# A change to a kernel

A Trainium2 kernel in raw Bass. Each change is traced through the code before it is run; then its result is given, and at the end why.

## The inputs

The reference program's inputs, by name, type and shape:

~~~text
x: float32 [32, 128, 128]
ctx_1024: float32 [32, 128, 128]
L0_attn_wq: float32 [16, 128, 8]
L0_attn_bq: float32 [16, 1, 8]
L0_attn_wk: float32 [16, 128, 8]
L0_attn_bk: float32 [16, 1, 8]
L0_attn_wv: float32 [16, 128, 8]
L0_attn_bv: float32 [16, 1, 8]
L0_attn_wo: float32 [128, 128]
L0_attn_bo: float32 [128]
L0_xattn_Wk: float32 [8, 8]
L0_xattn_Wq: float32 [8, 8]
L0_xattn_Wv: float32 [8, 8]
L0_xattn_Wo: float32 [128, 128]
L0_ffn_W1: float32 [512, 128]
L0_ffn_b1: float32 [512]
L0_ffn_W2: float32 [128, 512]
L0_ffn_b2: float32 [128]
~~~

## The kernel

This version passes the check below. Parts that the changes do not touch are left out, as marked.

~~~python
import struct
from contextlib import ExitStack
import concourse.bass as bass
from concourse import mybir
F32 = mybir.dt.float32
F16 = mybir.dt.float16
BF16 = mybir.dt.bfloat16
ALU = mybir.AluOpType
ACT = mybir.ActivationFunctionType
AXX = mybir.AxisListType.X
AX2 = mybir.AxisListType.XY
RMAX = bass.bass_isa.ReduceOp.max
B, S, D, H, E = 32, 128, 128, 16, 8
FF = 512
HALVES = 2
HH = H // HALVES
HQ = 4
PAIR = 2 * S
PAIRS = B // 2
# ... lines 20 to 23 left out
GROUPS_HALF = GROUPS // HALVES
GROUP_ROWS = 32
MAX_AT = GROUP_ROWS - 1
ROW_STEP = 4
MROW = 256.0
MROW_PAIR = struct.unpack("<f", struct.pack("<HH", 0x5C00, 0x5C00))[0]
Q_PARTS = (0, 0, 1)
K_PARTS = (0, 1, 0)
MAGIC = 12582912.0
NAMES = ("sq", "sk", "cq", "ck")
# ... lines 34 to 38 left out
RNG, TOP, SC, INV, ZR, ZU, ZP, LO, HI, OUT, ROUT, EOUT = range(12)
# ... lines 40 to 43 left out
LEAD_PAIRS = 5
ORDER = [("S", i) for i in range(LEAD_PAIRS)]
for _i in range(PAIRS - LEAD_PAIRS):
    ORDER += [("C", _i), ("S", LEAD_PAIRS + _i)]
ORDER += [("C", _i) for _i in range(PAIRS - LEAD_PAIRS, PAIRS)]
RING = 4
# ... lines 50 to 59 stand in the diff
class Task:
    def __init__(self, kind, m, pos):
        self.kind, self.m, self.pos = kind, m, pos
# ... lines 63 to 68 stand in the diff
    @property
    def k(self):
        return "sk" if self.kind == "S" else "ck"
SEQ = [Task(kind, 2 * i + half, 2 * at + half) for at, (kind, i) in enumerate(ORDER) for half in range(2)]
S_POS = {t.m: t.pos for t in SEQ if t.kind == "S"}
C_POS = {t.m: t.pos for t in SEQ if t.kind == "C"}
S_FIRST = {S_POS[2 * i]: i for i in range(PAIRS)}
# ... lines 76 to 85 stand in the diff
def decoder_layer(nc, xT, xN, cT, cN, wq, wk, wv, bq, bk, bv, woT_u, bo, Wk, Wq, Wv, woT_x,
                  w1T, b1, w2T, b2, out):
    with ExitStack() as ctx:
        def sb(name, shape, dt=F32):
            return ctx.enter_context(nc.sbuf_tensor(name, shape, dt))
        def sem(name):
            return ctx.enter_context(nc.semaphore(name))
        ident, ident_b = sb("ident", [128, 128]), sb("ident_b", [128, 128], BF16)
        head_mask = sb("head_mask", [128, H, E])
        wq_sb, wk_sb, wv_sb = sb("wq_sb", [128, D]), sb("wk_sb", [128, D]), sb("wv_sb", [128, D])
        wq_g, wk_g = sb("wq_g", [128, D]), sb("wk_g", [128, D])
        bqk_row, one_cell, bqk_sb = sb("bqk_row", [1, 2, D]), sb("one_cell", [1, 1]), sb("bqk_sb", [128, 2])
        bv_sb = sb("bv_sb", [128, 1])
        bv_wide = sb("bv_wide", [128, 128])
        wo_self, wo_cross, wo_raw = sb("wo_self", [128, D]), sb("wo_cross", [128, D]), sb("wo_raw", [128, D])
# ... lines 101 to 105 left out
        eps_col, magic_col = sb("eps_col", [128, 1]), sb("magic_col", [128, 1])
        minus_half = sb("minus_half", [128, 1])
        w1_sb, w2_sb = sb("w1_sb", [128, FF]), sb("w2_sb", [128, FF])
        w1_q, w2_q = sb("w1_q", [128, FF], BF16), sb("w2_q", [128, FF], BF16)
        w_abs, ones_2 = sb("w_abs", [128, 2]), sb("ones_2", [2, 128])
        w_top, w_top_diag = sb("w_top", [2, 1]), sb("w_top_diag", [2, 2])
# ... lines 112 to 115 left out
        xT_in = [sb(f"xT_in{i}", [128, PAIR]) for i in range(LOADS)]
# ... lines 117 to 119 left out
        x_bias = [sb(f"x_bias{i}", [128, 2, D]) for i in range(RING)]
        q_full, k_full, ck_full = sb("q_full", [128, PAIR]), sb("k_full", [128, PAIR]), sb("ck_full", [128, PAIR])
        cq_full = [sb(f"cq_full{i}", [128, PAIR]) for i in range(RING)]
        parts = {n: sb(f"parts_{n}", [128, 2, PAIR], F16) for n in NAMES}
# ... lines 124 to 126 left out
        stack = {n: [w.bitcast(F16).rearrange("r (a t) -> r a t", a=HQ) for w in stack_words[n]] for n in NAMES}
        x1_all = arena_q[:, 0:B * D].rearrange("p (b d) -> p b d", b=B)
        v_words = {"S": arena_q[:, B * D:2 * B * D], "C": arena_h[:, RING * 4 * words:RING * 4 * words + B * D]}
        v_tile = H * 32
        def v_aug(kind, ring, half):
            at = (2 * ring + half) * v_tile
            return v_words[kind][:, at:at + v_tile].rearrange("p (h c) -> p h c", h=H)
        def v_places(words_, i, first, count):
            return words_.rearrange("p (b i j c) -> p b i j c", i=2, j=4, c=32)[:, :, i, :, first:first + count]
        def v_pair(kind, ring):
            return v_words[kind][:, 2 * ring * v_tile:2 * (ring + 1) * v_tile]
# ... lines 138 to 150 stand in the diff
        hq = arena_q[:, :].bitcast(BF16).rearrange("p (c t) -> p c t", c=NHC)
        xqT = sb("xqT", [128, B * S], BF16)
        x_magic = [sb(f"x_magic{i}", [128, CH]) for i in range(2)]
        x_int = [sb(f"x_int{i}", [128, CH], BF16) for i in range(2)]
        ext = [sb(f"ext{i}", [128, 2]) for i in range(2)]
# ... lines 156 to 162 left out
        ps = ctx.enter_context(nc.psum_tensor("ps", [128, 8 * 512], F32))
        def bank(i, n=1):
# ... lines 165 to 167 left out
        ps_u = bank(4)
        ps_t = bank(5)
        ps_x = bank(6)
        ps_o = bank(7)
# ... lines 172 to 174 left out
        s_xT = [sem(f"xT_landed{i}") for i in range(LOADS)]
# ... lines 176 to 178 left out
        s_stack = {n: [sem(f"stack_{n}{i}_landed") for i in range(RING)] for n in NAMES}
        s_maxrow = [sem(f"max_row_landed{i}") for i in range(2)]
        s_out = [sem(f"out_stored{i}") for i in range(4)]
        b_turned, b_ready = sem("bq_bk_turned"), sem("bq_bk_ready")
        wg_ready, cleared, c_cleared = sem("group_weights_ready"), sem("self_stacks_cleared"), sem("cross_stacks_cleared")
        masks, columns, v_ready = sem("masks_ready"), sem("columns_ready"), sem("v_tiles_ready")
        mask_step, v_zeroed = sem("mask_step"), sem("v_zeroed")
        v0_zeroed, v0_ready = sem("first_v_zeroed"), sem("first_v_ready")
        blks, pe_setup, folded = sem("blocks_ready"), sem("setup_products_done"), sem("folded_weights_ready")
        w_ready, w_step, dve_step = sem("w_abs_ready"), sem("w_quant_step"), sem("dve_step")
        p1, p2, pv = sem("scores_done"), sem("shifted_done"), sem("pv_done")
        mt, tu, ta, oo, tx = (sem("max_turned"), sem("u_turned"), sem("att_turned"), sem("o_done"),
                              sem("x1_turned"))
        pqk, pvv, pck = sem("qk_projected"), sem("v_projected"), sem("ck_projected")
        mx, rs, an, yy, bs, ag = (sem("max_done"), sem("recip_done"), sem("att_done"), sem("y_done"),
                                  sem("stats_done"), sem("mean_var_done"))
        ve, rq, xn = sem("var_eps_done"), sem("rstd_done"), sem("x_new_done")
        ex, mte, ue, tae, txe = (sem("exp_done"), sem("max_rows_out"), sem("u_out"), sem("attT_out"),
                                 sem("cq_full_out"))
        eqk, evv, eck = sem("qk_full_out"), sem("v_out"), sem("ck_full_out")
        split_hi = {n: sem(f"split_hi_{n}") for n in NAMES}
        split_done = {n: sem(f"split_{n}") for n in NAMES}
        xb, vc, mm = sem("x_bias_done"), sem("v_ctx_done"), sem("min_max_done")
# ... lines 202 to 204 left out
        w_turned, w_diag, w_shared = sem("w_abs_turned"), sem("w_abs_diagonal"), sem("w_abs_shared")
# ... lines 206 to 219 left out
        def by_group(tile):
            return tile.rearrange("p (e g a) -> p g e a", g=GROUPS, a=HQ)
        def in_groups(tile):
            return tile.rearrange("p (g e a) -> p g e a", g=GROUPS, a=HQ)
        def need(eng, semaphore, count):
            if count > 0:
                eng.wait_ge(semaphore, count)
        def landed(i, ring, each=16):
            return (i // ring + 1) * each
# ... lines 229 to 236 left out
        def _(sp):
# ... lines 238 to 276 left out
            def ffn_loads():
                sp.dma_start(w1_sb[:, :], w1T).then_inc(w_ffn, 16)
# ... lines 279 to 282 left out
            def slot(k):
                nxt = task(k + 1)
                self_fill, cross_fill = S_FIRST.get(k + FILL_AT), C_FIRST.get(k + FILL_AT)
                if self_fill is not None:
                    if self_fill < RING:
                        sp.wait_ge(cleared, 1 if self_fill == 0 else 2)
# ... lines 289 to 292 left out
                if cross_fill is not None:
# ... lines 294 to 296 left out
                    fill("ck", K_PARTS, cross_fill)
                if nxt is not None:
                    sp.wait_ge(mte, nxt.pos + 1)
                    sp.dma_start(stack[nxt.q][nxt.ring][MAX_AT::GROUP_ROWS, :, nxt.half * S:nxt.half * S + S],
                                 max_rows[nxt.par][:, :]).then_inc(s_maxrow[nxt.par], 16)
                if self_fill is not None and self_fill > 0:
# ... lines 303 to 313 stand in the diff
            for g in range(NG):
                if g < NG - 1:
                    sp.wait_ge(f_za, g + 1)
                else:
                    sp.wait_ge(f_zd, 1)
# ... lines 319 to 322 left out
        def _(pool):
# ... lines 324 to 329 left out
            pool.memset(magic_col[:, :], MAGIC).then_inc(columns, 1)
# ... lines 331 to 335 left out
            pool.affine_select(out=head_mask[:, :, :], in_=head_mask[:, :, :], compare_op=ALU.is_ge, fill=0.0,
                               base=0, pattern=[[-E, H], [0, E]], channel_multiplier=1).then_inc(mask_step, 1)
# ... lines 338 to 340 left out
            def v_ones(words_):
                for i in range(2):
                    last = pool.memset(v_places(words_, i, 16 * i + E, E), 1.0)
                last.then_inc(v_ready, 1)
            rest = v_words["S"][:, 2 * v_tile:]
# ... lines 346 to 348 left out
            def blocks():
# ... lines 350 to 355 left out
                for b in range(2):
                    for i in range(2):
                        pool.tensor_tensor(places[:, b, i, :, :], small_w[:, 2, :].unsqueeze(1).broadcast_to([128, 4, E]),
                                           masked[:, b, i, :, :], ALU.mult)
                pool.wait_ge(w_out, 16 * 3)
                pool.tensor_tensor(bv_wide[:, :], bv_sb[:, 0:1].broadcast_to([128, 128]),
                                   zero_col[:, 0:1].broadcast_to([128, 128]), ALU.add).then_inc(blks, 1)
            def cross_ring(r):
                pool.memset(v_pair("C", r), 0.0).then_inc(v_zeroed, 1)
                pool.memset(stack_words["ck"][r], MROW_PAIR)
                pool.memset(stack_words["cq"][r], 0.0).then_inc(c_cleared, 1)
# ... lines 367 to 386 stand in the diff
                    if i == 0:
# ... lines 388 to 394 stand in the diff
                if i is not None:
                    pool.wait_ge(s_cN[i % LOADS], landed(i, LOADS))
                    if i >= RING:
                        pool.wait_ge(pv, 2 * C_POS[2 * (i - RING) + 1] + 2)
                    src = cN_in[i % LOADS][:, :, :].rearrange("p h (b i j e) -> p (h b) i j e", b=2, i=2, j=4)
                    for col in range(2):
                        dst = v_places(v_pair("C", i % RING), col, 16 * col, E)
                        last = pool.tensor_tensor(dst, src[:, :, col, :, :],
# ... lines 403 to 409 stand in the diff
                i = C_FIRST.get(k + CK_AT)
                if i is not None:
                    pool.wait_ge(eck, i + 1)
                    split(pool, "ck", ck_full[:, :], i)
# ... lines 414 to 418 left out
            def x2_bias(c):
                t = x2_all[:, c * 8:(c + 1) * 8, :]
                pool.tensor_tensor(t, t, b2_wide[:, :].unsqueeze(1).broadcast_to([128, 8, D]),
                                   ALU.add).then_inc(f_b, 1)
# ... lines 423 to 425 left out
            for g in range(NG):
# ... lines 427 to 431 left out
                pool.tensor_tensor(r[:, 0, :], mv[:, :, 1], qs[1][:, EOUT:EOUT + 1].broadcast_to([128, 4]), ALU.add).then_inc(f_ve, 1)
                pool.tensor_tensor(r[:, 3, :], mv[:, :, 0], minus_col[:, 0:1].broadcast_to([128, 4]), ALU.mult)
                pool.wait_ge(f_ve, g + 1)
                pool.tensor_tensor(r[:, 1, :], r[:, 0, :], minus_half[:, 0:1].broadcast_to([128, 4]), ALU.pow).then_inc(f_rx, 1)
                pool.wait_ge(f_rx, g + 1)
                pool.tensor_tensor(r[:, 2, :], r[:, 3, :], r[:, 1, :], ALU.mult).then_inc(f_sh, 1)
        @block.scalar
        def _(act):
# ... lines 440 to 481 stand in the diff
                    act.activation(probs[1][:, :], ps_s2, ACT.Exp, scale=SCALE).then_inc(ex, 1)
# ... lines 483 to 516 stand in the diff
                if c >= 2:
                    act.wait_ge(f_xi, c - 1)
                act.activation(x_magic[c % 2][:, :], x2_all[:, c * 8:(c + 1) * 8, :].rearrange("p b d -> p (b d)"),
                               ACT.Identity, bias=magic_col[:, :], scale=qs[0][:, INV:INV + 1]).then_inc(f_xm, 1)
            def xqT_out(c):
                act.wait_ge(f_xt, c + 1)
                act.copy(xqT[:, c * CH:(c + 1) * CH], bank(c % 2).bitcast(BF16)).then_inc(f_xo, 1)
# ... lines 524 to 528 left out
            for u in range(NU):
                c, hc = divmod(u, NHC)
                act.wait_ge(f_h, u + 1)
                act.activation(hT[:, hc, c * CH:(c + 1) * CH], bank(2 + 2 * (u % 3), 2), ACT.Gelu,
                               bias=b1_sb[:, hc:hc + 1], scale=qs[0][:, OUT:OUT + 1]).then_inc(f_g, 1)
# ... lines 534 to 559 left out
        def _(dve):
# ... lines 561 to 580 left out
            def folded_weights():
# ... lines 582 to 584 left out
                dve.tensor_copy(wo_cross[:, :], ps_t[:, 2 * D:3 * D]).then_inc(folded, 1)
            def weight_extremes():
                dve.wait_ge(w_ffn, 16 * 4)
                for j, w in enumerate((w1_sb, w2_sb)):
                    dve.tensor_reduce(w_abs[:, j:j + 1], w[:, :], AXX, ALU.max, apply_absolute_value=True).then_inc(w_ready, 1)
# ... lines 590 to 594 left out
            def weight_top():
                dve.wait_ge(w_turned, 1)
                own_step(dve.tensor_reduce(w_top[:, :], ps_t[0:2, 2 * S:3 * S], AXX, ALU.max))
                dve.tensor_scalar(w_top_diag[:, :], ident[0:2, 0:2], w_top[:, 0:1], None, ALU.mult).then_inc(w_diag, 1)
            def weight_scale():
                dve.wait_ge(w_shared, 1)
                own_step(dve.tensor_scalar(w_scale[:, :], ps_t[:, 3 * S:3 * S + 2], 1.0 / 127.0, 1e-8, ALU.mult, ALU.max))
            def weight_ints():
                for j, (w, q) in enumerate(((w1_sb, w1_q), (w2_sb, w2_q))):
                    dve.wait_ge(w_magic, j + 1)
                    dve.tensor_scalar(q[:, :], low_words(w[:, :]), -127.0, 127.0, ALU.max, ALU.min).then_inc(w_ints, 1)
            def x2_extremes(i):
                first, count = EXT_AT[i]
                rows = x2_all[:, first:first + count, :]
                dve.wait_ge(xn, C_POS[first + count - 1] + 1)
# ... lines 610 to 616 stand in the diff
                    dve.wait_ge(p1, 2 * b.pos + (half + 1))
                    if half == 0:
                        need(dve, mt, b.pos - 1)
                    dve.tensor_reduce(neg_max[b.par][:, HH * half:HH * half + HH],
                                      ps_s1.rearrange("p (h k) -> p h k", h=HH), AXX, ALU.max,
                                      negate=True).then_inc(mx, 1)
                if k == -5:
# ... lines 624 to 645 stand in the diff
                    weight_top()
                maximum(1)
                if k == 1:
                    weight_extremes()
# ... lines 650 to 669 stand in the diff
                    x2_extremes(i)
            over_slots(slot)
            step = [0]
            def own(ins):
# ... lines 674 to 676 left out
            def shared_extremes(i):
                dve.wait_ge(f_et, i + 1)
                own(dve.tensor_reduce(top[i][:, :], ps_ext[0:2, 0:128], AXX, ALU.max))
                dve.tensor_scalar(top_diag[i][:, :], ident[0:2, 0:2], top[i][:, 0:1], None, ALU.mult).then_inc(f_top, 1)
# ... lines 681 to 766 left out
            for b in range(4):
                last = dve.tensor_scalar(out_order(y_out[g % 4][:, b, :]),
                                         bank(g)[:, b * D:(b + 1) * D].rearrange("p (e h) -> p e h", h=H),
                                         o_mv[g % 4][:, b, 0:1], o_root[g % 4][:, 1, b:b + 1], ALU.subtract, ALU.mult)
            last.then_inc(f_zd, 1)
        @block.tensor
        def _(pe):
            pe.wait_ge(columns, 1)
            pe.wait_ge(w_b, 32)
            for j in range(2):
                last = pe.matmul(ps_t[:, j:j + 1], bqk_row[0:1, j, :], one_cell[0:1, 0:1], start=True, stop=True,
                                 skip_group_check=True)
            last.then_inc(b_turned, 1)
            def setup_products():
                pe.wait_ge(blks, 1)
                pe.wait_ge(b_ready, 1)
                pe.matmul(ps_t[:, 0:D], bv_wide[:, :], wo_self[:, :], start=True, stop=True, skip_group_check=True)
                pe.matmul(ps_t[:, D:2 * D], blk_k[:, :], blk_q[:, :].rearrange("p (g a e) -> p g e a", g=GROUPS, a=HQ),
                          start=True, stop=True, skip_group_check=True)
# ... lines 786 to 793 stand in the diff
                def scores(half):
                    s, s_half = (z, 1) if half == 0 else (a, 0)
                    if b is not None:
                        if half == 0 and b.half == 0:
                            for n in (b.q, b.k):
                                pe.wait_ge(s_stack[n][b.ring], landed(b.pair, RING, 16 * NTERM))
                        need(pe, mx, 2 * b.pos + half)
                    if s is not None:
                        if s_half == 0:
                            pe.wait_ge(s_maxrow[s.par], 16 * (s.pos // 2 + 1))
                        need(pe, ex, 2 * s.pos + s_half)
                    for j in range(HQ):
                        for g in range(GROUPS_HALF):
                            at = (HQ * g + j) * S
                            last = j == HQ - 1 and g == GROUPS_HALF - 1
                            if b is not None:
                                q, kk = operands(b)
# ... lines 811 to 815 left out
                            if s is not None:
                                q, kk = operands(s)
                                r = GROUP_ROWS * (GROUPS_HALF * s_half + g)
                                ins = pe.matmul(ps_s2[:, at:at + S], kk[r:r + GROUP_ROWS, j, :], q[r:r + GROUP_ROWS, j, :],
                                                start=True, stop=True, skip_group_check=True)
                                if last:
                                    ins.then_inc(p2, 1)
                def product(half):
                    if z is None:
# ... lines 825 to 831 stand in the diff
                            pe.wait_ge(vc, z.pair + 1)
# ... lines 833 to 856 stand in the diff
                        pe.wait_ge(eqk, 2 * vv + 2)
                        for half in range(2):
                            last = pe.matmul(ps_o[:, half * D:(half + 1) * D], xT_in[vv % LOADS][:, half * S:(half + 1) * S],
# ... lines 860 to 920 stand in the diff
                if c >= 2:
                    pe.wait_ge(f_xo, c - 1)
                for b in range(8):
                    last = pe.transpose(bank(c % 2).bitcast(BF16)[:, b * S:(b + 1) * S],
                                        x_int[c % 2][:, b * S:(b + 1) * S], ident_b[:, :])
                last.then_inc(f_xt, 1)
            def share_extremes(i):
                pe.wait_ge(f_ext, i + 1)
                pe.transpose(ps_ext[0:2, 0:128], ext[i][:, :], ident[:, :]).then_inc(f_et, 1)
                pe.wait_ge(f_top, i + 1)
                pe.matmul(ps_ext[:, 128:130], ones_2[:, :], top_diag[i][:, :], start=True, stop=True,
                          skip_group_check=True).then_inc(f_all, 1)
# ... lines 933 to 936 left out
            for u in range(NU):
# ... lines 938 to 941 left out
                for i in range(2):
                    last = pe.matmul(bank(2 + 2 * (u % 3) + i), w1_q[:, hc * 128:(hc + 1) * 128],
# ... lines 944 to 1009 left out
~~~

## The check

Each version is built for the chip and then run in the instruction-level simulator with its race detector on. The run must end, and the outputs must be finite and agree with the reference within bounds. A version can fail by a data race, a semaphore race, a deadlock, NaN or inf, wrong values, a read of memory that it has not written, or a refusal by the build. The simulator fills memory that was never written with NaN and refuses most reads of bytes that still belong to an earlier tile.

## Change 1, to the kernel above

~~~diff
--- before.py
+++ after.py
@@ -50,10 +50,9 @@
 LOADS = 2
 TASKS = 2 * B
 FIRST_SLOT, LAST_SLOT = -5, TASKS + 3
-QK_AT, V_AT, CK_AT, FILL_AT, VC_AT, BIAS_AT = 5, 4, 5, 4, 3, -1
-XT_AT, XN_AT, CT_AT, CN_AT = 7, 3, 8, 6
+Q_AT, K_AT, V_AT, CK_AT, FILL_AT, VC_AT, BIAS_AT = 6, 5, 4, 5, 4, 3, -1
+XT_AT, XT_LEAD_AT, XN_AT, CT_AT, CN_AT = 8, 7, 3, 8, 6
 CROSS_RING_AT = (1, 3, 5, 7)
-LEAD_SLOTS = 2
 EXT_AT = [(4 * i, 4) for i in range(B // 4 - 1)] + [(B - 4, 2), (B - 2, 2)]
 NEXT = len(EXT_AT)
 EXT_SLOTS = {TASKS - 2: (0, 1), TASKS - 1: (2, 3), TASKS: (4, 5), TASKS + 1: (6,), TASKS + 2: (7,)}
@@ -63,6 +62,8 @@
         self.pair, self.half = divmod(m, 2)
         self.ring = self.pair % RING
         self.par = pos % 2
+        self.at = pos // 2
+        self.lane = self.at % 2
     @property
     def q(self):
         return "sq" if self.kind == "S" else "cq"
@@ -76,10 +77,25 @@
 C_FIRST = {C_POS[2 * i]: i for i in range(PAIRS)}
 def task(k):
     return SEQ[k] if 0 <= k < TASKS else None
-def tasks_to(k):
-    return min(max(k + 1, 0), TASKS)
-def s_to(k):
-    return sum(p <= k for p in S_POS.values())
+def whole(k):
+    t = task(k)
+    return t if t is not None and t.half == 1 else None
+def pairs_to(k):
+    return min(max(k + 1, 0), TASKS) // 2
+def s_pairs_to(k):
+    return sum(S_POS[2 * i + 1] <= k for i in range(PAIRS))
+def q_pair(k):
+    i = S_FIRST.get(k + Q_AT)
+    if i is not None and i >= LEAD_PAIRS:
+        return i
+    i = S_FIRST.get(k + K_AT)
+    return i if i is not None and i < LEAD_PAIRS else None
+def k_pair(k):
+    return S_FIRST.get(k + K_AT)
+def v_pair_of(k):
+    return S_FIRST.get(k + V_AT)
+def ck_pair(k):
+    return C_FIRST.get(k + CK_AT)
 def over_slots(slot):
     for k in range(FIRST_SLOT, LAST_SLOT + 1):
         slot(k)
@@ -138,13 +154,13 @@
         neg_max = [sb(f"neg_max{i}", [128, H]) for i in range(2)]
         max_rows = [sb(f"max_rows{i}", [H, S], F16) for i in range(2)]
         probs = [sb(f"probs{i}", [128, HH * S]) for i in range(HALVES)]
-        u_sb = sb("u_sb", [128, 2 * S])
-        r_sum, att, attT = sb("r_sum", [128, H]), sb("att", [128, H, E]), sb("attT", [128, S])
-        y_sb = [sb(f"y_sb{i}", [128, D]) for i in range(2)]
-        stats = sb("stats", [128, 6])
-        mean_var = [sb(f"mean_var{i}", [128, 2]) for i in range(2)]
-        var_eps = [sb(f"var_eps{i}", [128, 1]) for i in range(2)]
-        rstd = [sb(f"rstd{i}", [128, 1]) for i in range(2)]
+        u_sb = sb("u_sb", [128, 4 * S])
+        r_sum, att, attT = sb("r_sum", [128, 2 * H]), sb("att", [128, 2 * H, E]), sb("attT", [128, PAIR])
+        y_sb = [sb(f"y_sb{i}", [128, 2, D]) for i in range(2)]
+        stats = sb("stats", [128, 2, 6])
+        mean_var = [sb(f"mean_var{i}", [128, 2, 2]) for i in range(2)]
+        var_eps = [sb(f"var_eps{i}", [128, 2]) for i in range(2)]
+        rstd = [sb(f"rstd{i}", [128, 2]) for i in range(2)]
         x2_all = sb("x2_all", [128, B, D])
         x2_ext = sb("x2_ext", [128, 2, NEXT])
         hT = arena_h[:, :].rearrange("p (c t) -> p c t", c=NHC)
@@ -303,11 +319,13 @@
                     fill("sk", K_PARTS, self_fill)
                 if cross_fill is not None:
                     fill("cq", Q_PARTS, cross_fill)
-                for at, first, load in ((XT_AT, S_FIRST, load_xT), (XN_AT, S_FIRST, load_xN),
-                                        (CT_AT, C_FIRST, load_cT), (CN_AT, C_FIRST, load_cN)):
-                    i = first.get(k + at)
-                    if i is not None and not (load is load_xT and i < LOADS) and not (load is load_xN and i == 0):
-                        load(i)
+                for at, pairs, load in ((XT_LEAD_AT, range(LOADS, LEAD_PAIRS), load_xT),
+                                        (XT_AT, range(LEAD_PAIRS, PAIRS), load_xT), (XN_AT, range(1, PAIRS), load_xN)):
+                    if S_FIRST.get(k + at) in pairs:
+                        load(S_FIRST[k + at])
+                for at, load in ((CT_AT, load_cT), (CN_AT, load_cN)):
+                    if k + at in C_FIRST:
+                        load(C_FIRST[k + at])
                 if k == -2:
                     ffn_loads()
             over_slots(slot)
@@ -367,20 +385,22 @@
                 pool.wait_ge(v_zeroed, 2 + r)
                 v_ones(v_pair("C", r))
             def slot(k):
-                v = task(k - 4)
+                v = whole(k - 4)
                 if v is not None:
-                    pool.wait_ge(ag, v.pos + 1)
-                    pool.tensor_tensor(var_eps[v.par][:, :], mean_var[v.par][:, 1:2], eps_col[:, :], ALU.add).then_inc(ve, 1)
-                    pool.wait_ge(ve, v.pos + 1)
-                    need(pool, xn, v.pos - 1)
-                    pool.tensor_tensor(rstd[v.par][:, :], var_eps[v.par][:, :], minus_half[:, :], ALU.pow).then_inc(rq, 1)
+                    pool.wait_ge(ag, 2 * v.at + 2)
+                    pool.tensor_tensor(var_eps[v.lane][:, :], mean_var[v.lane][:, :, 1],
+                                       eps_col[:, 0:1].broadcast_to([128, 2]), ALU.add).then_inc(ve, 1)
+                    pool.wait_ge(ve, v.at + 1)
+                    need(pool, xn, 2 * (v.at - 1))
+                    pool.tensor_tensor(rstd[v.lane][:, :], var_eps[v.lane][:, :],
+                                       minus_half[:, 0:1].broadcast_to([128, 2]), ALU.pow).then_inc(rq, 1)
                 i = S_FIRST.get(k + FILL_AT)
                 if i:
                     pool.wait_ge(eqk, 2 * i + 2)
                     split(pool, "sk", k_full[:, :], i)
                 i = C_FIRST.get(k + FILL_AT)
                 if i is not None:
-                    pool.wait_ge(txe, 2 * i + 2)
+                    pool.wait_ge(txe, i + 1)
                     split(pool, "cq", cq_full[i % RING][:, :], i)
                 i = S_FIRST.get(k + BIAS_AT)
                 if i is not None:
@@ -388,7 +408,7 @@
                         pool.wait_ge(folded, 1)
                     pool.wait_ge(s_xN[i % RING], landed(i, RING))
                     if i >= RING:
-                        pool.wait_ge(yy, S_POS[2 * (i - RING) + 1] + 1)
+                        pool.wait_ge(yy, S_POS[2 * (i - RING)] // 2 + 1)
                     pool.tensor_tensor(x_bias[i % RING][:, :, :], xN_in[i % RING][:, :, :],
                                        bias_self[:, :].unsqueeze(1).broadcast_to([128, 2, D]), ALU.add).then_inc(xb, 1)
                 i = C_FIRST.get(k + VC_AT)
@@ -403,7 +423,7 @@
                                                   zero_col[:, 0:1].unsqueeze(2).unsqueeze(3).broadcast_to([128, 4, 4, E]),
                                                   ALU.add)
                     last.then_inc(vc, 1)
-                i = S_FIRST.get(k + QK_AT)
+                i = k_pair(k)
                 if i:
                     pool.wait_ge(eqk, 2 * i + 1)
                     split(pool, "sq", q_full[:, :], i)
@@ -440,42 +460,41 @@
             act.dma_start(wq_sb[:, :], wq).then_inc(w_q, 16)
             act.dma_start(wk_sb[:, :], wk).then_inc(w_k, 16)
             act.preload_act_table_set("natural_log_exp_and_others")
+            def q_out(i):
+                if i == 0:
+                    act.wait_ge(b_ready, 1)
+                act.wait_ge(pqk, 2 * i + (2 if i < LEAD_PAIRS else 1))
+                need(act, split_done["sq"], i)
+                act.activation(q_full[:, :], ps_o[:, 0:PAIR], ACT.Identity, bias=bqk_sb[:, 0:1]).then_inc(eqk, 1)
+            def k_out(i):
+                act.wait_ge(pqk, 2 * i + 2)
+                need(act, split_done["sk"], i)
+                act.activation(k_full[:, :], ps_o[:, PAIR:2 * PAIR], ACT.Identity, bias=bqk_sb[:, 1:2]).then_inc(eqk, 1)
+            def v_out(i):
+                if i == 0:
+                    act.wait_ge(v0_ready, 2)
+                else:
+                    act.wait_ge(v_ready, 1)
+                act.wait_ge(pvv, i + 1)
+                if i >= RING:
+                    act.wait_ge(pv, 2 * S_POS[2 * (i - RING) + 1] + 2)
+                src = ps_o[:, 0:2 * D].rearrange("p (b i j e) -> p b i j e", b=4, i=2, j=4)
+                for col in range(2):
+                    last = act.copy(v_places(v_pair("S", i % RING), col, 16 * col, E), src[:, :, col, :, :])
+                last.then_inc(evv, 1)
+            def ck_out(i):
+                act.wait_ge(pck, i + 1)
+                need(act, split_done["ck"], i)
+                act.copy(ck_full[:, :], ps_o[:, 0:PAIR]).then_inc(eck, 1)
+            def first_sk():
+                act.wait_ge(split_done["sk"], 1)
+                act.wait_ge(cleared, 1)
+                for t, part in enumerate(K_PARTS):
+                    act.dma_start(stack["sk"][0][t::ROW_STEP, :, :],
+                                  parts["sk"][:, part, :]).then_inc(s_stack["sk"][0], 16)
             def slot(k):
-                a, z, w, v, nxt = task(k), task(k - 1), task(k - 2), task(k - 4), task(k + 1)
-                def evacuations():
-                    i = S_FIRST.get(k + QK_AT)
-                    if i is not None:
-                        if i == 0:
-                            act.wait_ge(b_ready, 1)
-                        act.wait_ge(pqk, i + 1)
-                        for j, (full, name) in enumerate(((q_full, "sq"), (k_full, "sk"))):
-                            need(act, split_done[name], i)
-                            act.activation(full[:, :], ps_o[:, j * PAIR:(j + 1) * PAIR], ACT.Identity,
-                                           bias=bqk_sb[:, j:j + 1]).then_inc(eqk, 1)
-                    i = S_FIRST.get(k + V_AT)
-                    if i is not None:
-                        if i == 0:
-                            act.wait_ge(v0_ready, 2)
-                        else:
-                            act.wait_ge(v_ready, 1)
-                        act.wait_ge(pvv, i + 1)
-                        if i >= RING:
-                            act.wait_ge(pv, 2 * S_POS[2 * (i - RING) + 1] + 2)
-                        src = ps_o[:, 0:2 * D].rearrange("p (b i j e) -> p b i j e", b=4, i=2, j=4)
-                        for col in range(2):
-                            last = act.copy(v_places(v_pair("S", i % RING), col, 16 * col, E), src[:, :, col, :, :])
-                        last.then_inc(evv, 1)
-                        if i == 0:
-                            act.wait_ge(split_done["sk"], 1)
-                            act.wait_ge(cleared, 1)
-                            for t, part in enumerate(K_PARTS):
-                                act.dma_start(stack["sk"][0][t::ROW_STEP, :, :],
-                                              parts["sk"][:, part, :]).then_inc(s_stack["sk"][0], 16)
-                    i = C_FIRST.get(k + CK_AT)
-                    if i is not None:
-                        act.wait_ge(pck, i + 1)
-                        need(act, split_done["ck"], i)
-                        act.copy(ck_full[:, :], ps_o[:, 0:PAIR]).then_inc(eck, 1)
+                a, z, nxt = task(k), task(k - 1), task(k + 1)
+                zz, w, v = whole(k - 1), whole(k - 2), whole(k - 5)
                 if z is not None:
                     act.wait_ge(p2, 2 * z.pos + 2)
                     need(act, pv, 2 * z.pos)
@@ -483,34 +502,40 @@
                 if nxt is not None:
                     act.wait_ge(mt, nxt.pos + 1)
                     need(act, s_maxrow[nxt.par], 16 * (nxt.pos // 2))
-                    act.mul(max_rows[nxt.par][:, :], ps_x[0:H, S:2 * S], 1.0 / MROW).then_inc(mte, 1)
-                if k >= LEAD_SLOTS:
-                    evacuations()
+                    act.mul(max_rows[nxt.par][:, :], ps_x[0:H, PAIR:PAIR + S], 1.0 / MROW).then_inc(mte, 1)
+                if q_pair(k - 1) is not None and q_pair(k - 1) >= LEAD_PAIRS:
+                    q_out(q_pair(k - 1))
+                if v_pair_of(k - 1) is not None:
+                    v_out(v_pair_of(k - 1))
                 if a is not None:
                     act.wait_ge(p2, 2 * a.pos + 1)
                     need(act, pv, 2 * a.pos - 1)
                     act.activation(probs[0][:, :], ps_s2, ACT.Exp, scale=SCALE).then_inc(ex, 1)
-                if k < LEAD_SLOTS:
-                    evacuations()
-                if z is not None:
-                    act.wait_ge(pv, 2 * z.pos + 2)
-                    need(act, tu, z.pos)
-                    act.copy(u_sb[:, :], ps_u[:, 0:2 * S]).then_inc(ue, 1)
+                if v is not None and v.kind == "S":
+                    act.wait_ge(tx, v.pair + 1)
+                    need(act, split_done["cq"], v.pair - RING + 1)
+                    act.copy(cq_full[v.ring][:, :], ps_x[:, 0:PAIR]).then_inc(txe, 1)
+                if zz is not None:
+                    act.wait_ge(pv, 2 * zz.pos + 2)
+                    need(act, tu, zz.at)
+                    act.copy(u_sb[:, :], ps_u).then_inc(ue, 1)
                 if w is not None:
-                    act.wait_ge(ta, w.pos + 1)
-                    if v is not None and v.kind == "S":
-                        act.wait_ge(tx, v.m + 1)
-                    need(act, oo, w.pos)
-                    act.copy(attT[:, :], ps_x[:, 0:S]).then_inc(tae, 1)
+                    act.wait_ge(ta, w.at + 1)
+                    need(act, oo, w.at)
+                    act.copy(attT[:, :], ps_x[:, 0:PAIR]).then_inc(tae, 1)
+                if q_pair(k) is not None and q_pair(k) < LEAD_PAIRS:
+                    q_out(q_pair(k))
+                if k_pair(k) is not None:
+                    k_out(k_pair(k))
+                if ck_pair(k) is not None:
+                    ck_out(ck_pair(k))
+                if k == FIRST_SLOT:
+                    first_sk()
                 if k == 3:
                     act.wait_ge(w_step, 3)
-                    for j, w in enumerate((w1_sb, w2_sb)):
-                        act.activation(w[:, :], w[:, :], ACT.Identity, bias=magic_col[:, :],
+                    for j, w_ in enumerate((w1_sb, w2_sb)):
+                        act.activation(w_[:, :], w_[:, :], ACT.Identity, bias=magic_col[:, :],
                                        scale=w_inv[:, j:j + 1]).then_inc(w_magic, 1)
-                if v is not None and v.kind == "S":
-                    act.wait_ge(tx, v.m + 1)
-                    need(act, split_done["cq"], v.pair - RING + 1)
-                    act.copy(cq_full[v.ring][:, v.half * S:v.half * S + S], ps_x[:, 2 * S:3 * S]).then_inc(txe, 1)
             over_slots(slot)
             act.preload_act_table(ACT.Gelu)
             def x_to_magic(c):
@@ -610,7 +635,8 @@
                 dve.tensor_reduce(x2_ext[:, 0, i:i + 1], rows, AX2, ALU.max).then_inc(mm, 1)
                 dve.tensor_reduce(x2_ext[:, 1, i:i + 1], rows, AX2, ALU.min, negate=True).then_inc(mm, 1)
             def slot(k):
-                b, w, x, v = task(k + 2), task(k - 2), task(k - 3), task(k - 4)
+                b = task(k + 2)
+                w, x, v = whole(k - 2), whole(k - 3), whole(k - 4)
                 def maximum(half):
                     if b is None:
                         return
@@ -624,22 +650,30 @@
                     pair_0()
                 maximum(0)
                 if w is not None:
-                    u = ps_t[:, 0:2 * S].rearrange("p (h c) -> p h c", c=16)
-                    dve.wait_ge(tu, w.pos + 1)
+                    u = ps_t.rearrange("p (h c) -> p h c", c=16)
+                    dve.wait_ge(tu, w.at + 1)
                     dve.reciprocal(r_sum[:, :], u[:, :, E]).then_inc(rs, 1)
                 if v is not None:
-                    dve.wait_ge(rq, v.pos + 1)
-                    if v.kind == "S":
-                        dst, src = in_groups(x1_all[:, v.m, :]), by_group(y_sb[v.par][:, :])
+                    for i in range(2):
+                        dve.wait_ge(bs, 2 * v.at + i + 1)
+                        dve.bn_aggr(mean_var[v.lane][:, i, :], stats[:, i, :]).then_inc(ag, 1)
+                if w is not None:
+                    dve.wait_ge(rs, w.at + 1)
+                    need(dve, ta, w.at)
+                    dve.tensor_tensor(att[:, :, :], u[:, :, 0:E], r_sum[:, :].unsqueeze(2).broadcast_to([128, 2 * H, E]),
+                                      ALU.mult).then_inc(an, 1)
+                if x is not None:
+                    dve.wait_ge(oo, x.at + 1)
+                    if x.kind == "S":
+                        dve.wait_ge(xb, x.pair + 1)
+                        dve.tensor_tensor(y_sb[x.lane][:, :, :], ps_o[:, 0:2 * D].rearrange("p (t d) -> p t d", t=2),
+                                          x_bias[x.ring][:, :, :], ALU.add).then_inc(yy, 1)
                     else:
-                        dst, src = x2_all[:, v.m, :], y_sb[v.par][:, :]
-                    dve.tensor_scalar(dst, src, mean_var[v.par][:, 0:1], rstd[v.par][:, :],
-                                      ALU.subtract, ALU.mult).then_inc(xn, 1)
-                if w is not None:
-                    dve.wait_ge(rs, w.pos + 1)
-                    need(dve, ta, w.pos)
-                    dve.tensor_tensor(att[:, :, :], u[:, :, 0:E], r_sum[:, :].unsqueeze(2).broadcast_to([128, H, E]),
-                                      ALU.mult).then_inc(an, 1)
+                        dve.wait_ge(xn, S_POS[x.m] + 1)
+                        for i in range(2):
+                            last = dve.tensor_tensor(by_group(y_sb[x.lane][:, i, :]), by_group(ps_o[:, i * D:(i + 1) * D]),
+                                                     in_groups(x1_all[:, x.m - 1 + i, :]), ALU.add)
+                        last.then_inc(yy, 1)
                 if k == 1:
                     folded_weights()
                 if k == 2:
@@ -650,20 +684,19 @@
                 if k == 2:
                     weight_scale()
                     own_step(dve.reciprocal(w_inv[:, :], w_scale[:, :]))
+                if v is not None:
+                    dve.wait_ge(rq, v.at + 1)
+                    for i in range(2):
+                        if v.kind == "S":
+                            dst, src = in_groups(x1_all[:, v.m - 1 + i, :]), by_group(y_sb[v.lane][:, i, :])
+                        else:
+                            dst, src = x2_all[:, v.m - 1 + i, :], y_sb[v.lane][:, i, :]
+                        dve.tensor_scalar(dst, src, mean_var[v.lane][:, i, 0:1], rstd[v.lane][:, i:i + 1],
+                                          ALU.subtract, ALU.mult).then_inc(xn, 1)
                 if x is not None:
-                    dve.wait_ge(oo, x.pos + 1)
-                    if x.kind == "S":
-                        dve.wait_ge(xb, x.pair + 1)
-                        dst, own, residual = y_sb[x.par][:, :], ps_o[:, 0:D], x_bias[x.ring][:, x.half, :]
-                    else:
-                        dve.wait_ge(xn, S_POS[x.m] + 1)
-                        dst, own, residual = (by_group(y_sb[x.par][:, :]), by_group(ps_o[:, 0:D]),
-                                              in_groups(x1_all[:, x.m, :]))
-                    dve.tensor_tensor(dst, own, residual, ALU.add).then_inc(yy, 1)
-                    dve.wait_ge(yy, x.pos + 1)
-                    dve.bn_stats(stats[:, :], y_sb[x.par][:, :]).then_inc(bs, 1)
-                    dve.wait_ge(bs, x.pos + 1)
-                    dve.bn_aggr(mean_var[x.par][:, :], stats[:, :]).then_inc(ag, 1)
+                    dve.wait_ge(yy, x.at + 1)
+                    for i in range(2):
+                        dve.bn_stats(stats[:, i, :], y_sb[x.lane][:, i, :]).then_inc(bs, 1)
                 if k == 4:
                     weight_ints()
                 for i in EXT_SLOTS.get(k, ()):
@@ -786,8 +819,8 @@
                 pe.matmul(ps_t[:, 2 * D:3 * D], blk_v[:, :], wo_raw[:, :], start=True, stop=True,
                           skip_group_check=True).then_inc(pe_setup, 1)
             def slot(k):
-                b, a, z, w, x, v, nxt = (task(k + 2), task(k), task(k - 1), task(k - 2), task(k - 3), task(k - 4),
-                                         task(k + 1))
+                b, a, z, nxt = task(k + 2), task(k), task(k - 1), task(k + 1)
+                w, x, v = whole(k - 2), whole(k - 3), whole(k - 5)
                 def operands(t):
                     tok = slice(t.half * S, t.half * S + S)
                     return stack[t.q][t.ring][:, :, tok], stack[t.k][t.ring][:, :, tok]
@@ -825,7 +858,7 @@
                         return
                     pe.wait_ge(ex, 2 * z.pos + half + 1)
                     if half == 0:
-                        need(pe, ue, z.pos)
+                        need(pe, ue, z.at)
                         if z.kind == "S":
                             pe.wait_ge(evv, z.pair + 1)
                         else:
@@ -833,24 +866,30 @@
                     heads_of = v_aug(z.kind, z.ring, z.half)
                     for g in range(GROUPS_HALF):
                         for j in range(HQ):
-                            last = pe.matmul(ps_u[32 * j:32 * j + 32, half * S:(half + 1) * S],
+                            at = (2 * z.half + half) * S
+                            last = pe.matmul(ps_u[32 * j:32 * j + 32, at:at + S],
                                              heads_of[:, HQ * (GROUPS_HALF * half + g) + j, :],
                                              probs[half][:, (HQ * g + j) * S:(HQ * g + j + 1) * S],
                                              start=(g == 0), stop=(g == GROUPS_HALF - 1), skip_group_check=True)
                     last.then_inc(pv, 1)
                 def projections():
-                    qk, vv, ck = S_FIRST.get(k + QK_AT), S_FIRST.get(k + V_AT), C_FIRST.get(k + CK_AT)
-                    if qk is not None or vv is not None or ck is not None:
-                        need(pe, yy, tasks_to(k - 4))
-                    if qk is not None:
-                        if qk == 0:
+                    qq, kk, vv, ck = q_pair(k), k_pair(k), v_pair_of(k), ck_pair(k)
+                    if not qq is kk is vv is ck is None:
+                        need(pe, yy, pairs_to(k - 3))
+                    if qq is not None:
+                        if qq == 0:
                             pe.wait_ge(wg_ready, 2)
-                        pe.wait_ge(s_xT[qk % LOADS], landed(qk, LOADS))
-                        need(pe, evv, qk)
-                        for j, w_g in enumerate((wq_g, wk_g)):
-                            last = pe.matmul(ps_o[:, j * PAIR:(j + 1) * PAIR], w_g[:, :], xT_in[qk % LOADS][:, :], start=True,
-                                             stop=True, skip_group_check=True)
-                        last.then_inc(pqk, 1)
+                        pe.wait_ge(s_xT[qq % LOADS], landed(qq, LOADS))
+                        need(pe, evv, qq)
+                        if qq >= LEAD_PAIRS:
+                            pe.wait_ge(eck, qq - LEAD_PAIRS + 1)
+                        pe.matmul(ps_o[:, 0:PAIR], wq_g[:, :], xT_in[qq % LOADS][:, :], start=True, stop=True,
+                                  skip_group_check=True).then_inc(pqk, 1)
+                    if kk is not None:
+                        if kk >= LEAD_PAIRS:
+                            pe.wait_ge(eqk, 2 * kk + 1)
+                        pe.matmul(ps_o[:, PAIR:2 * PAIR], wk_g[:, :], xT_in[kk % LOADS][:, :], start=True, stop=True,
+                                  skip_group_check=True).then_inc(pqk, 1)
                     if vv is not None:
                         if vv == 0:
                             pe.wait_ge(w_v, 16)
@@ -860,61 +899,70 @@
                                              wv_sb[:, :], start=True, stop=True, skip_group_check=True)
                         last.then_inc(pvv, 1)
                     if ck is not None:
+                        need(pe, evv, min(LEAD_PAIRS + ck, PAIRS))
+                        need(pe, eck, ck)
                         pe.wait_ge(s_cT[ck % LOADS], landed(ck, LOADS))
                         pe.wait_ge(folded, 1)
                         pe.matmul(ps_o[:, 0:PAIR], g_cross[:, :], cT_in[ck % LOADS][:, :], start=True, stop=True,
                                   skip_group_check=True).then_inc(pck, 1)
                 scores(0)
                 product(0)
+                if x is not None:
+                    pe.wait_ge(tae, x.at + 1)
+                    need(pe, yy, x.at)
+                    if k_pair(k - 1) is not None:
+                        pe.wait_ge(eqk, 2 * k_pair(k - 1) + 2)
+                    if ck_pair(k - 1) is not None:
+                        pe.wait_ge(eck, ck_pair(k - 1) + 1)
+                    for i in range(2):
+                        last = pe.matmul(ps_o[:, i * D:(i + 1) * D], attT[:, i * S:(i + 1) * S],
+                                         (wo_self if x.kind == "S" else wo_cross)[:, :], start=True, stop=True,
+                                         skip_group_check=True)
+                    last.then_inc(oo, 1)
                 if nxt is not None:
                     pe.wait_ge(masks, 1)
                     pe.wait_ge(mx, 2 * nxt.pos + 2)
                     need(pe, mte, nxt.pos)
-                    need(pe, tae, tasks_to(k - 3))
-                    need(pe, txe, s_to(k - 5))
-                    pe.transpose(ps_x[0:H, S:2 * S], neg_max[nxt.par][:, :], ident[:, :]).then_inc(mt, 1)
+                    need(pe, tae, pairs_to(k - 3))
+                    need(pe, txe, s_pairs_to(k - 6))
+                    pe.transpose(ps_x[0:H, PAIR:PAIR + S], neg_max[nxt.par][:, :], ident[:, :]).then_inc(mt, 1)
                 if w is not None:
-                    pe.wait_ge(ue, w.pos + 1)
-                    need(pe, an, w.pos)
-                    if w.pos == 0:
-                        pe.wait_ge(folded, 1)
-                        pe.wait_ge(w_ready, 2)
-                        pe.transpose(ps_t[0:2, 2 * S:3 * S], w_abs[:, :], ident[:, :]).then_inc(w_turned, 1)
-                    if w.pos == 1:
+                    pe.wait_ge(ue, w.at + 1)
+                    need(pe, an, w.at)
+                    if w.at == 0:
                         pe.wait_ge(w_step, 2)
-                    for blk in range(2):
+                    for blk in range(4):
                         last = pe.transpose(ps_t[:, blk * S:(blk + 1) * S], u_sb[:, blk * S:(blk + 1) * S], ident[:, :])
                     last.then_inc(tu, 1)
-                if k >= LEAD_SLOTS:
-                    projections()
+                if k == 2:
+                    pe.wait_ge(folded, 1)
+                    pe.wait_ge(w_ready, 2)
+                    pe.transpose(ps_t[0:2, 2 * S:3 * S], w_abs[:, :], ident[:, :]).then_inc(w_turned, 1)
                 scores(1)
+                if v is not None and v.kind == "S":
+                    pe.wait_ge(xn, v.pos + 1)
+                    need(pe, tae, pairs_to(k - 3))
+                    need(pe, mte, min(max(k + 2, 0), TASKS))
+                    for i in range(2):
+                        last = pe.transpose(ps_x[:, i * S:(i + 1) * S], x1_all[:, v.m - 1 + i, :], ident[:, :])
+                    last.then_inc(tx, 1)
                 product(1)
-                if k < LEAD_SLOTS:
-                    projections()
+                if w is not None:
+                    pe.wait_ge(an, w.at + 1)
+                    need(pe, mte, min(max(k + 2, 0), TASKS))
+                    need(pe, tae, w.at)
+                    need(pe, txe, s_pairs_to(k - 6))
+                    for i in range(2):
+                        last = pe.transpose(ps_x[:, i * S:(i + 1) * S],
+                                            att[:, i * H:(i + 1) * H, :].rearrange("p h e -> p (h e)"), ident[:, :])
+                    last.then_inc(ta, 1)
+                projections()
                 if k == 0:
                     setup_products()
-                if x is not None:
-                    pe.wait_ge(tae, x.pos + 1)
-                    need(pe, yy, x.pos)
-                    for first, at, n, each in ((S_FIRST, QK_AT, eqk, 2), (S_FIRST, V_AT, evv, 1), (C_FIRST, CK_AT, eck, 1)):
-                        i = first.get(k + at)
-                        if i is not None:
-                            pe.wait_ge(n, each * (i + 1))
-                    pe.matmul(ps_o[:, 0:D], attT[:, :], (wo_self if x.kind == "S" else wo_cross)[:, :],
-                              start=True, stop=True, skip_group_check=True).then_inc(oo, 1)
-                if w is not None:
-                    pe.wait_ge(an, w.pos + 1)
-                    need(pe, mte, tasks_to(k + 1))
-                    need(pe, tae, tasks_to(k - 3))
-                    need(pe, txe, s_to(k - 5))
-                    pe.transpose(ps_x[:, 0:S], att[:, :, :].rearrange("p h e -> p (h e)"), ident[:, :]).then_inc(ta, 1)
-                    if w.pos == 0:
-                        pe.wait_ge(w_diag, 1)
-                        pe.matmul(ps_t[:, 3 * S:3 * S + 2], ones_2[:, :], w_top_diag[:, :], start=True, stop=True,
-                                  skip_group_check=True).then_inc(w_shared, 1)
-                if v is not None and v.kind == "S":
-                    pe.wait_ge(xn, v.pos + 1)
-                    pe.transpose(ps_x[:, 2 * S:3 * S], x1_all[:, v.m, :], ident[:, :]).then_inc(tx, 1)
+                if k == 2:
+                    pe.wait_ge(w_diag, 1)
+                    pe.matmul(ps_t[:, 3 * S:3 * S + 2], ones_2[:, :], w_top_diag[:, :], start=True, stop=True,
+                              skip_group_check=True).then_inc(w_shared, 1)
             over_slots(slot)
             def turn_x(c):
                 pe.wait_ge(f_xi, c + 1)
~~~

### Trace

1. Hunks in order.
- Constants: `QK_AT` splits into `Q_AT=6`/`K_AT=5`; `XT_AT=8`, `XT_LEAD_AT=7`; `LEAD_SLOTS` goes.
- Task gains `at`, `lane`; helpers `whole`, `pairs_to`, `s_pairs_to`, `q_pair`, `k_pair`, `v_pair_of`, `ck_pair`.
- SBUF: `u_sb`, `r_sum`, `att`, `attT`, `y_sb`, `stats`, `mean_var`, `var_eps`, `rstd` become two tasks wide, about 3 KiB more per partition.
- SP: load slots.
- Pool: rstd per pair; counts of `ag`, `ve`, `xn`, `txe`, `yy` change.
- ACT: evacuations reordered; `u`, `attT`, `cq_full` copied per pair; max rows move to `ps_x[0:H, 256:384]`.
- DVE: reciprocal, att, y, stats, normalise per pair.
- PE: ps_u full bank, ps_t full bank, ps_x[0:256] shared by attT and x1, ps_o projections split, setup steps moved to `k == 2`.

2. Positions. ORDER gives S0..S4 at indices 0..4, then C_i at 5+2i and S_i (i≥5) at 2i-4; C11..C15 fill 27..31. First positions are even. `whole(k-2)` and `whole(k-4)` exist for odd k, `whole(k-3)` and `whole(k-5)` for even k. Late q and v are at even slots; k, lead q and ck at odd slots.

3. Does ps_x[0:256] get overwritten while ACT still reads it? `ta` is written at odd k, `tx` at even k, never in one slot. `tx` at k waits `tae` ≥ pairs_to(k-3), which includes the `ta` of slot k-1. `ta` at odd k waits `txe` ≥ s_pairs_to(k-6), which includes the `tx` of slot k-1 (v = k-6). Both wait `mte` ≥ k+2, so the max row of slot k is out. The `mt` transpose at slot k waits `mte` ≥ k+1, `tae` pairs_to(k-3), `txe` s_pairs_to(k-6). The Trainium skill counts two engines on one bank and quadrant as a collision even at disjoint columns; these counts order all three readers of bank 6.

4. ps_o, bank 7. The steady cycle for late S pair with first position p: q at slot p-6, k at p-5, v at p-4, ck of the next C at p-3. For S5 (p=12): q at 6, k at 7, v at 8, C1's ck at 9.
- q waits `eck` ≥ 5-5+1 = 1: C0's ck of slot 5 is out; also `evv` 5.
- k waits `eqk` ≥ 11, q_out(5) done: ten from five lead pairs plus one.
- v waits `eqk` ≥ 12.
- ck 1 waits `evv` ≥ min(6,16), v of pair 5 out, and `eck` ≥ 1.
In the tail, ck 11 needs `evv` 16, and S15 at index 26 precedes it.

5. Can the output product at even slot k hit an unread projection? Slot k-1 held only k/lead-q or ck; the waits on `eqk` 2·k_pair(k-1)+2 and `eck` close both. What was issued at k-2 (late q or v) is waited by the k, lead-q or ck of k-1: lead q by `need(pe, evv, qq)`. After the product, projections wait `yy` ≥ pairs_to(k-3), which for even k includes x itself. The chain `not qq is kk is vv is ck is None` is the negation of the whole chain, so it skips the wait only when all are None. DVE's read of ps_o is therefore alone on the bank.

6. Lead, slots -5 to 3. Slot -5: q, k of pair 0, `pqk` 2; q_out waits 2, k_out 2, `eqk` 2. Slot -4: v0 waits `eqk` 2. ACT slot -3: v_out(0) before q_out(1); PE's q of pair 1 at slot -3 waits `evv` 1. No loop. `first_sk` in ACT slot -5 waits `split_done["sk"]` 1, from DVE's `pair_0()` at k = -5, and `cleared`, whose full order is left out; nothing printed ties it to v.

7. ps_u, bank 4: column (2·half_task+half)·S, 0..511, so 2048 bytes, one bank. `start=(g == 0)` clears bits of one quadrant; the skill says data stay, and the finished group of the first task needs no more accumulation. ACT copies after `pv` ≥ 2·zz.pos+2; the next pair's product(0) waits `ue` ≥ z.at. For task 2, at=1, `ue` ≥ 1. `u_sb` reuse: `need(act, tu, zz.at)`.

8. ps_t and the setup. PE k=0 writes folded products; DVE k=1 reads. At k=2, w = whole(0) is None, so no u transpose touches ps_t; PE waits `folded`, `w_ready` 2, writes columns 256..383; DVE's `weight_top` releases `w_diag`; the end of PE slot 2 writes columns 384..385; `weight_scale` reads. At k=3, w.at=0 waits `w_step` 2, the second own_step, before overwriting all 512 columns. DVE's maximum(1) at slot 2 needs scores(1), issued after `w_turned` and before the `w_diag` wait, so no cycle. Later `an` ≥ w.at guards reuse.

9. Statistics. bn_stats at even k, `bs` +2 per pair; bn_aggr at odd k+1 waits 2·at+1 and 2·at+2; Pool waits `ag` 2·at+2. Is `rstd[lane]` overwritten early? `xn` ≥ 2(at-1) covers pair at-2, two increments per pair. `mean_var[lane]`: DVE's normalise of at-2 already waited `rq`, after Pool's read. y_sb[lane]: written at pair at, its last reader is the normalise of at-2, earlier on DVE and covered by DVE's own `yy` wait for pair at-1. For C, one `yy` comes from the last of two ops; the strict FIFO of VectorE and the explicit `yy` wait cover both.

10. Cross waits. DVE slot k odd: recip (tu, PE slot k), aggr (own stats of k-1), att, maximum(1), then normalise on `rq`. Pool slot k starts with that rstd; its earlier waits concern slots up to k-1. PE's `tx` at k+1 waits `xn` v.pos+1, which DVE slot k gave. ACT's cq copy at k+1 follows exp0, whose scores(1) PE issued before tx. Pool's cq split waits `txe` i+1: C0 at slot 6, and S0's v = whole(1) gives ACT slot 6. PE needs that stack at slot 8. No cycle.

11. Ends. LAST_SLOT = 67: v = task 63, normalised at 67. Extreme 7 at slot 66 covers m 28..29, C_POS[29] = 61, needs `xn` 62, given in slot 65. Extreme 6 at 65 needs m 27, position 59, `xn` 60, given in 63. The last, m 30..31, is not in EXT_SLOTS; its call is left out. `x_bias` reuse: `yy` ≥ S index + 1, right for per-pair counts. C's residual waits `xn` S_POS[x.m]+1, both halves.

12. Loads. xT pair 5 at slot 4; pair 3's v read its buffer at slot 2. Lead pair 2 at slot -3; v0 at slot -4. The guards inside `load_xT` are left out. Operands: Pool's pow on [128,2] with a broadcast is SBUF only; slices are in bounds, and `r_sum` is 32 wide against 512/16 = 32 groups.

13. Forecast. Nothing found fails. The riskiest access is the shared ps_x[0:256], closed by `need(pe, txe, s_pairs_to(k - 6))` and `need(pe, tae, pairs_to(k - 3))`; next is bank 7, closed by the `evv`/`eck`/`eqk` counts. The rest of the risk is in unprinted waits on recounted semaphores. The version is expected to pass.

Verdict before the run: it passes the check (chance of passing: 82 in 100).

### Result

The version passed the check. It also gave the right result on a Trainium2 chip.

## Why change 1 passed

A near version failed with a data race:

~~~text
PsumBankConflict: PSUM bank conflict (core 0): Activation READ(ps) and the earlier PE WRITE(ps) both use PSUM bank 7, partitions 0-31, and nothing orders them: the earlier instruction is PE instruction #4 and engine Activation is only synchronized with PE instructions through #3.
Prior Instruction I-3725 :  PE Matmult out=[dt.float32@ps_set+3840:[[4096, 128], [1, 256]]] in=[dt.float32@xT_in0_set:[[256, 128], [1, 256]], dt.float32@wk_g_set:[[128, 128], [1, 128]]] start_tensor_calc=True stop_tensor_calc=True tile_size=(128, 128) tile_position=(0, 0)  update:S[qk_projected]++1
[cut]
~~~

From that version to this one (the hunks that bear on the fault; 4 others are left out):

~~~diff
--- before.py
+++ after.py
@@ -464,5 +464,5 @@
                 if i == 0:
                     act.wait_ge(b_ready, 1)
-                act.wait_ge(pqk, 2 * i + 1)
+                act.wait_ge(pqk, 2 * i + (2 if i < LEAD_PAIRS else 1))
                 need(act, split_done["sq"], i)
                 act.activation(q_full[:, :], ps_o[:, 0:PAIR], ACT.Identity, bias=bqk_sb[:, 0:1]).then_inc(eqk, 1)
~~~

The easiest place to break is bank 7 in the lead slots. `q_pair(k)` returns the same pair as `k_pair(k)` there, so PE issues the `wq_g` product into `ps_o[:, 0:PAIR]` and at once the `wk_g` product into `ps_o[:, PAIR:2 * PAIR]`; only pairs from `LEAD_PAIRS` on have `pe.wait_ge(eqk, 2 * kk + 1)` between them. `qk_projected` now rises after each product. `act.wait_ge(pqk, 2 * i + (2 if i < LEAD_PAIRS else 1))` makes ScalarE's q copy wait for both.

The near version waited for `2 * i + 1`. Its message names a PE write from `xT_in0_set` and `wk_g_set` at +3840, which is bank 7's start 3584 plus 256: the k half. The Activation read was ordered only through PE #3, likely the q product of pair 0. The rule, in the message and in the Trainium skill's PSUM page, is that two engines may not touch one bank and quadrant unordered, even at disjoint columns.

For a late pair the value 1 is enough: pair 5's q brings the count to 11, and its k product is not issued until `eqk` 11.

The trace in hindsight. Step 6 decided it by recording "q_out waits 2, k_out 2", but it gave no bank reason, and step 13 credited bank 7 to the `evv`/`eck`/`eqk` counts without `pqk`, the one the near version got wrong. Step 4 covers the late pairs correctly: 11 for k, 12 for v. Steps 3 and 5 recount right: `pairs_to(k-3)` covers the `ta` of slot k-1 and, at even k, x itself. Steps 6, 8, 10 and 12 lean on unprinted bodies: `pair_0`, `own_step`, Pool's full order and the load guards. The simulator pass settles those doubts for the check; the chip run gave a right result.

To carry over. When one increment after two products into one PSUM bank is split into one per product, check that the reader of the first half still waits for the second product wherever PE issues both without a wait between.
